# A change to a kernel

A Trainium2 kernel in raw Bass. Each change is traced through the code before it is run; then its result is given, and at the end why.

## The inputs

The reference program's inputs, by name, type and shape:

~~~text
L0_attn_x: float32 [4, 1024, 256]
L0_attn_W_kvd: float32 [256, 64]
L0_attn_b_kvd: float32 [64]
L0_attn_W_ku: float32 [64, 2048]
L0_attn_b_ku: float32 [2048]
L0_attn_W_vu: float32 [64, 2048]
L0_attn_b_vu: float32 [2048]
L0_attn_W_kr: float32 [64, 1024]
L0_attn_b_kr: float32 [1024]
L0_attn_W_qd: float32 [256, 192]
L0_attn_b_qd: float32 [192]
L0_attn_W_qu: float32 [192, 2048]
L0_attn_b_qu: float32 [2048]
L0_attn_W_qr: float32 [192, 1024]
L0_attn_b_qr: float32 [1024]
L0_attn_W_o: float32 [2048, 256]
L0_attn_b_o: float32 [256]
L0_ffn_weight: float32 [256, 256]
L0_ffn_bias: float32 [256]
~~~

## The kernel

This version passes the check below. Parts that the changes do not touch are left out, as marked.

~~~python
from contextlib import ExitStack
import numpy as np
import concourse.bass as bass
from concourse import mybir
F32 = mybir.dt.float32
F32R = mybir.dt.float32r
BF16 = mybir.dt.bfloat16
ACT = mybir.ActivationFunctionType
ALU = mybir.AluOpType
AX = mybir.AxisListType
ds = bass.ds
P = 128
NB, SEQ, HID = 4, 1024, 256
NH, HD, RD = 16, 128, 64
KVC, QC = 64, 192
NT = SEQ // P
HALF = SEQ // 2
PAIRS = NH // 2
SCALE = float(np.float32(1.0 / np.sqrt(HD + RD)))
EPS = 1e-5
MASKED = 1.0e30
LONG_SHORT = tuple((NT - 1 - n, n) for n in range(NT // 2))
BLOCKS = len(LONG_SHORT)
SCORE_ITEMS = 4
DRAIN = 3
GROUPS = 5
KEY_CHUNKS = {qt: [(c, max(256, min(HALF, (qt + 1) * P - c))) for c in range(0, (qt + 1) * P, HALF)] for qt in range(NT)}
KEY_CHUNKS[4] = [(0, 384), (384, 256)]
KEY_COLUMN = {qt: P if qt == 4 else 0 for qt in range(NT)}
assert all((long + 2) // 2 + (short + 2) // 2 == GROUPS for long, short in LONG_SHORT)
ROPE_K, QUERY_X, QUERY_Y = range(3)
PROJ_ITEMS = 3
ROPE_OPS, HI_OPS = 10, 4
LN_STEPS = 9
PROLOGUE = (("transpose", 0), ("transpose", 1), ("down", 0), ("down", 1), ("project", ROPE_K), ("project", QUERY_X),
            ("project", QUERY_Y), ("linear", 0), ("linear", 1), ("natural", 0), ("natural", 1))
NEXT_PAIR = {(0, 0): [("project", ROPE_K)], (0, 3): [("project", QUERY_X), ("project", QUERY_Y)]}
Y_BLOCK = 0
END = SCORE_ITEMS
NEXT_READY = {(1, 3): [("transpose", 0)], (2, 1): [("transpose", 1)], (2, 3): [("down", 0)], (3, 1): [("down", 1)],
              (5, 3): [("linear", 0)], (6, 3): [("linear", 1)], (7, 3): [("natural", 0)], (7, END): [("natural", 1)]}
MIDDLE, NEXT_BATCH, FINAL = range(3)
def to_project(kind, n, x):
    return [] if kind == FINAL and n >= BLOCKS else NEXT_PAIR.get((n % BLOCKS, x), [])
def to_begin(kind, n, x):
    return NEXT_READY.get((n, x), []) if kind == NEXT_BATCH else []
def ring_items(kind):
    items = []
    for n in range(2 * BLOCKS):
        for x in (*range(SCORE_ITEMS), END):
            if x != END:
                items.append(("score", x, n))
            items += [(what, k, n) for what, k in to_project(kind, n, x) + to_begin(kind, n, x)]
    return items
RING_ITEMS = {kind: ring_items(kind) for kind in (MIDDLE, NEXT_BATCH, FINAL)}
STEP_ITEMS = BLOCKS * SCORE_ITEMS + PROJ_ITEMS
BATCH_ITEMS = PAIRS * STEP_ITEMS + len(PROLOGUE) - PROJ_ITEMS
assert STEP_ITEMS * 2 == len(RING_ITEMS[MIDDLE]) and BATCH_ITEMS % 2 == 0
assert BATCH_ITEMS == (PAIRS // 2 - 1) * len(RING_ITEMS[MIDDLE]) + len(RING_ITEMS[NEXT_BATCH])
WQ = 2 * 2 * P
WK = P
WP_COLS = 2 * WQ + 2 * WK
WV_COLS = 2 * 2 * HID
def build(nc, x, W_kvd, b_kvd, W_ku, b_ku, W_vu, b_vu, W_kr, b_kr, W_qd, b_qd, W_qu, b_qu, W_qr, b_qr,
          W_o, b_o, W_ffn, b_ffn, cos_t, sin_t, out):
    wp_dram = nc.dram_tensor("wp_scratch", (PAIRS, P, WP_COLS), F32R).ap()
    wv_dram = nc.dram_tensor("wv_scratch", (PAIRS, P, WV_COLS), F32R).ap()
    with ExitStack() as ctx:
        def sb(name, shape, dt=F32):
            return ctx.enter_context(nc.sbuf_tensor(name, shape, dt))
        T = dict(
            ident=sb("ident", [P, P]),
            ident_bf=sb("ident_bf", [P, P], BF16),
            mask_bf=sb("mask_bf", [P, P], BF16),
            cos=sb("cos", [P, SEQ]), sin=sb("sin", [P, SEQ]),
            w_down=sb("w_down", [P, 2, QC + KVC]), b_down=sb("b_down", [P, 2]),
            ffn_t=sb("ffn_t", [P, 2, HID]),
            bias_out=sb("bias_out", [P, HID]),
# ... lines 79 to 89 left out
def prepare(nc, T, x, W_kvd, b_kvd, W_ku, b_ku, W_vu, b_vu, W_kr, b_kr, W_qd, b_qd, W_qu, b_qu, W_qr, b_qr,
            W_o, b_o, W_ffn, b_ffn, cos_t, sin_t, wp_dram, wv_dram):
    with ExitStack() as ctx:
        ctx.enter_context(nc.allow_non_contiguous_dma(reason="biases as columns: a few thousand elements, once"))
        def sb(name, shape, dt=F32):
            return ctx.enter_context(nc.sbuf_tensor(name, shape, dt))
        def sem(name):
            return ctx.enter_context(nc.semaphore(name))
# ... lines 98 to 108 left out
        QA, QB, VU, KU = (slice(i * P, (i + 1) * P) for i in range(4))
        KU_BKU = slice(3 * P + 64, 4 * P + 1)
# ... lines 111 to 120 left out
        turn_ps = [ctx.enter_context(nc.psum_tensor(f"turn_ps{i}", [P, 2, 4 * P], F32)) for i in range(2)]
        fold_ps = ctx.enter_context(nc.psum_tensor("fold_ps", [P, 2, 512], F32))
        bias_ps = ctx.enter_context(nc.psum_tensor("bias_ps", [P, 512], F32))
        ffn_ps = ctx.enter_context(nc.psum_tensor("ffn_ps", [P, 512], F32))
# ... lines 125 to 136 left out
        CONST_DMAS = 2 + 2 + 3 + 2 + 1 + 4
        WHOLE_DMAS = 3 + 3 + 2 + 1
        TURN_DMAS = 4
        TURNS = PAIRS // 2
        AHEAD = 2
# ... lines 142 to 144 left out
            def load(turn):
                heads = ds(turn * (4 * HD), 4 * HD)
                for to, source in ((qu_a, W_qu[0:P, heads]), (qu_b, W_qu[P:QC, heads]), (ku, W_ku[:, heads]), (vu, W_vu[:, heads])):
                    sp.dma_start(to[:, :], source).then_inc(turn_loaded, 16)
            def store(p, i):
                sp.wait_ge(lo_ready, p * 3 + (3 + 3 * AHEAD))
                sp.dma_start(wp_dram[ds(p, 1)].rearrange("a p c -> p (a c)").bitcast(F32), wp_parts[i][:, :].bitcast(F32)).then_inc(parts_stored[i], 16)
                sp.dma_start(wv_dram[ds(p, 1)].rearrange("a p c -> p (a c)").bitcast(F32),
                             wv_parts[i][:, :, :, :].rearrange("p a b c -> p (a b c)").bitcast(F32)).then_inc(parts_stored[i], 16)
# ... lines 154 to 179 left out
            def load(to, source):
                pool.dma_start(to, source).then_inc(const_loaded, 16)
# ... lines 182 to 199 left out
        def _(pe):
            def turn(i, g):
                for h in range(2):
                    columns = slice((i * 2 + h) * HD, (i * 2 + h + 1) * HD)
                    to = turn_ps[i][:, h, :]
                    if h == 0 and i == 0:
                        pe.wait_ge(turn_loaded, g * (16 * TURN_DMAS) + 16 * TURN_DMAS)
                    pe.transpose(to[:, QA], qu_a[:, columns], ident[:, :])
# ... lines 208 to 240 left out
            def load(to, source):
                act.dma_start(to, source).then_inc(whole_loaded, 16)
# ... lines 243 to 328 left out
def wq_flat(w):
    return w[:, :, :, :].rearrange("p a b c -> p (a b c)")
class LayerNorm:
    def __init__(self, T, x_loaded, ln_step, root_ready, xn_ready):
        self.T, self.x_loaded, self.ln_step, self.root_ready, self.xn_ready = T, x_loaded, ln_step, root_ready, xn_ready
# ... lines 334 to 351 left out
    def square_root(self, act, b):
        act.wait_ge(self.ln_step, b * LN_STEPS + 4)
        act.activation(self.T["root"][:, :], self.T["var_eps"][:, :], ACT.Sqrt).then_inc(self.root_ready, 1)
# ... lines 355 to 372 left out
def layer(nc, T, x, wp_dram, wv_dram, out):
    with ExitStack() as ctx:
        def sb(name, shape, dt=F32):
            return ctx.enter_context(nc.sbuf_tensor(name, shape, dt))
        def sem(name):
            return ctx.enter_context(nc.semaphore(name))
# ... lines 379 to 404 left out
        ring = [ctx.enter_context(nc.psum_tensor(f"ring{i}", [P, SEQ], F32)) for i in range(2)]
        turn = [ctx.enter_context(nc.psum_tensor(f"turn{i}", [P, 512], F32)) for i in range(2)]
        u_ps = ctx.enter_context(nc.psum_tensor("u_ps", [P, 512], F32))
        o_ps = ctx.enter_context(nc.psum_tensor("o_ps", [P, 2, HID], F32))
# ... lines 409 to 426 left out
        SPREAD_DMAS = 4
        SWAP_DMAS = 4
        class At:
            def __init__(self, b, j, kind=MIDDLE, first=False):
                self.b = b
                self.kind, self.first = kind, first
                self.opening = first and isinstance(b, int) and b == 0
                self.item = b * BATCH_ITEMS + j * (2 * STEP_ITEMS) + len(PROLOGUE)
                self.pair = j * 2
                self.step = b * PAIRS + j * 2
                self.block = b * (PAIRS * BLOCKS) + j * (2 * BLOCKS)
                self.blocks = 2 * BLOCKS + (DRAIN if kind == FINAL else 0)
            def has(self, n):
                return n < 2 * BLOCKS and (n >= 0 or not self.opening)
            def next_pair(self, n):
                return 0 if self.kind == NEXT_BATCH and n >= BLOCKS else self.pair + n // BLOCKS + 1
            def has_next(self, n):
                return n < 2 * BLOCKS and not (self.kind == FINAL and n >= BLOCKS)
        def item_of(at, entry):
            return RING_ITEMS[at.kind].index(entry)
        def slot_of(i):
            return (len(PROLOGUE) + i) % 2
        def half_tiles(k):
            return slice(k * NT // 2, (k + 1) * NT // 2)
        def natural_columns(slot):
            return ring[slot][:, 0:NT // 2 * P].rearrange("p (t c) -> p t c", c=P)
        def groups_of(n):
            return [(w, qt, kt, min(2, qt + 1 - kt)) for w, qt in enumerate(LONG_SHORT[n % BLOCKS])
                    for kt in range(0, qt + 1, 2)]
        def probs_of(n, w, h):
            long, short = LONG_SHORT[n % BLOCKS]
            return probs[n % 2][h][:, (long + 1) * P * w:][:, 0:((long, short)[w] + 1) * P]
        def rope(engine, m, slot, steps=range(ROPE_OPS)):
            x_rows, y_rows, rows = slice(64, P), slice(0, 64), slice(0, P)
            cos, sin = T["cos"], T["sin"]
            for n in steps:
                if not (isinstance(m, int) and m == 0 and n == 0):
                    engine.wait_ge(rope_step, m * ROPE_OPS + n)
                if n == 0:
# ... lines 466 to 483 left out
        def low_keys(engine, m, slot):
            for h, rows in ((1, slice(0, 64)), (0, slice(64, P))):
                engine.wait_ge(hi_step, m * HI_OPS + 2 - h)
                engine.tensor_tensor(k_lo[slot][h][rows, :], k_rope[rows, :], k_hi[slot][h][rows, :].bitcast(F32),
                                     ALU.subtract).then_inc(k_lo_ready, 1)
        @block.sync
        def _(sp):
            def swap(m, which):
                if which == 0:
                    sp.wait_ge(evacuated, m * PROJ_ITEMS + ROPE_K + 1)
                else:
                    sp.wait_ge(evacuated, m * PROJ_ITEMS + PROJ_ITEMS)
                    sp.wait_ge(rope_step, m * ROPE_OPS + 3)
                for rows, source in ((0, k_rope if which == 0 else q_y), (64, k_rope if which == 0 else q_x)):
                    for a, b in ((rows, rows + 32), (rows + 32, rows)):
                        sp.dma_start(swapped[a:a + 32, :], source[b:b + 32, :]).then_inc(swap_done, 16)
            def load_wp(pair, projected=None):
                if projected is not None:
                    sp.wait_ge(ring_full, projected)
                sp.dma_start(wp[:, :].bitcast(F32), wp_dram[ds(pair, 1)].rearrange("a p c -> p (a c)").bitcast(F32)).then_inc(wp_loaded, 16)
            def load_wv(pair, slot, blocks_done=None):
                if blocks_done is not None:
                    sp.wait_ge(acc_ready, blocks_done * 2)
                sp.dma_start(wv[slot][:, :, :, :].rearrange("p a b c -> p (a b c)").bitcast(F32),
                             wv_dram[ds(pair, 1)].rearrange("a p c -> p (a c)").bitcast(F32)).then_inc(wv_loaded, 16)
            def stack(b):
                sp.wait_ge(down_lo, b * 2 + 2)
                for rows, part in ((slice(0, 64), qb_kv_hi), (slice(64, P), qb_kv_lo)):
                    sp.dma_start(kv_stack[rows, :].bitcast(F32), part[64:P, :].bitcast(F32)).then_inc(stacked, 16)
                    sp.dma_start(qb_stack[rows, :].bitcast(F32), part[0:64, :].bitcast(F32)).then_inc(stacked, 16)
            def spread_keys(slot, blocks_done=None):
                if blocks_done is not None:
                    sp.wait_ge(min_ready, blocks_done * SCORE_ITEMS)
                for keys, part in ((k_hi[slot], qb_kv_hi), (k_lo[slot], qb_kv_lo)):
                    sp.dma_start(keys[0][0:64, :].bitcast(F32), part[64:P, :].bitcast(F32)).then_inc(keys_spread[slot], 16)
                    sp.dma_start(keys[1][64:P, :].bitcast(F32), part[64:P, :].bitcast(F32)).then_inc(keys_spread[slot], 16)
            def store(b):
                sp.wait_ge(acc_ready, (b + 1) * (PAIRS * BLOCKS * 2))
                sp.dma_start(out[ds(b, 1)].rearrange("a (t p) d -> p (a t) d", p=P), acc[:, :, :]).then_inc(stored, 16)
            def double_step(at):
                for slot in range(2):
                    n = slot * BLOCKS
                    if not at.has_next(n):
                        continue
                    m = at.step + slot + 1
                    if at.kind == NEXT_BATCH and slot == 1:
                        stack(at.b + 1)
                        spread_keys(0, at.block + BLOCKS)
                    if not at.opening and at.first and slot == 0:
                        spread_keys(1, at.block)
                    swap(m, 0)
                    swap(m, 1)
                    if not at.opening and at.first and slot == 0:
                        store(at.b - 1)
                    if not (at.kind == FINAL):
                        after = 0 if at.kind == NEXT_BATCH and slot == 0 else 1 if at.kind == NEXT_BATCH else at.pair + slot + 2
                        load_wp(after, at.item + item_of(at, ("project", QUERY_Y, n + Y_BLOCK)) + 1)
                    load_wv(at.next_pair(n), 1 - slot, None if at.opening and slot == 0 else at.block + n)
            load_wp(0)
            load_wv(0, 0)
# ... lines 544 to 561 left out
        def _(pool):
            def load_x(b):
                pool.dma_start(x_sb[:, :, :], x[ds(b, 1)].rearrange("a (t p) d -> p (a t) d", p=P)).then_inc(x_loaded, 16)
            def residual(b):
                if not isinstance(b, int):
                    pool.wait_ge(xn_ready, b)
                for t in range(NT):
                    pool.tensor_tensor(x_sb[:, t, :], x_sb[:, t, :], T["bias_out"][:, :], ALU.add).then_inc(residual_ready, 1)
            def double_step(at):
                for slot in range(2):
                    if at.kind == NEXT_BATCH and slot == 1:
                        residual(at.b + 1)
                    if at.has_next(slot * BLOCKS):
                        rope(pool, at.step + slot + 1, 1 - slot, range(0, 3))
                        low_keys(pool, at.step + slot + 1, 1 - slot)
                        rope(pool, at.step + slot + 1, 1 - slot, range(3, ROPE_OPS))
            def load_next_x(b):
                pool.wait_ge(acc_ready, b * (PAIRS * BLOCKS * 2) + BLOCKS * 2)
                load_x(b + 1)
# ... lines 581 to 592 left out
        def _(act):
            def leave(what, k, item, slot, b, pair):
# ... lines 595 to 607 left out
                else:
                    act.activation((k_rope, q_x, q_y)[k][:, :], full, ACT.Identity,
                                   bias=bias_p[:, ds(pair, 1), k]).then_inc(evacuated, 1)
            def upcoming(at, n, x):
                if not at.has(n):
                    return
                for what, k in to_begin(at.kind, n, x):
                    item = item_of(at, (what, k, n))
                    leave(what, k, at.item + item, slot_of(item), at.b + 1, None)
            def evacuate(at, n, k):
                if not at.has_next(n):
                    return
                item = item_of(at, ("project", k, n))
                leave("project", k, at.item + item, slot_of(item), None, at.next_pair(n))
            def natural_high(b):
                act.wait_ge(nat_left, b * 2 + 2)
                act.activation(kv_nat[:, :, 0:KVC], nat_full, ACT.Identity).then_inc(nat_hi, 1)
            def high_keys_of(m, slot):
                act.wait_ge(rope_step, m * ROPE_OPS + 3)
                for h, rows in ((1, slice(0, 64)), (0, slice(64, P))):
                    act.activation(k_hi[slot][h][rows, :], k_rope[rows, :], ACT.Identity).then_inc(hi_step, 1)
            def high_queries_of(m, h, slot):
                act.wait_ge(rope_step, m * ROPE_OPS + 7 + h)
                act.activation(q_hi[slot][h][:, :], (q_x, q_y)[h][:, :], ACT.Identity).then_inc(hi_step, 1)
            def high_keys(at, n):
                if at.has_next(n):
                    high_keys_of(at.step + n // BLOCKS + 1, 1 - n // BLOCKS)
            def high_queries(at, n, h):
                if at.has_next(n):
                    high_queries_of(at.step + n // BLOCKS + 1, h, 1 - n // BLOCKS)
            def exponent(at, n, x):
                if not at.has(n):
                    return
                h, w = divmod(x, 2)
                act.wait_ge(min_ready, (at.block + n) * SCORE_ITEMS + x + 1)
                p = probs_of(n, w, h)
                r = (n * SCORE_ITEMS + x) % 8
                act.activation(p, p, ACT.Exp, scale=-1.0, bias=row_min[:, r:r + 1],
                               accum_out=row_sum[:, n % 4, w, h:h + 1]).then_inc(exp_ready, 1)
            def turned_high(at, n, g):
                if not at.has(n):
                    return
                width, r = groups_of(n)[g][3] * 2 * P, n * GROUPS + g
                act.wait_ge(turn_full, (at.block + n) * GROUPS + g + 1)
                act.activation(probs_hi[:, r % 4, 0:width], turn[r % 2][:, 0:width], ACT.Identity).then_inc(turned_hi, 1)
            def u_high(at, n, w):
                if at.has(n):
                    act.wait_ge(u_full, (at.block + n) * 2 + w + 1)
                    act.activation(u_hi[w][:, :], u_ps[:, 0:2 * P], ACT.Identity).then_inc(u_hi_ready, 1)
                if at.first and (n, w) == (-1, 1):
                    natural_high(at.b)
            def u_again(at, n, w):
                if not at.has(n):
                    return
                act.wait_ge(u_hi_ready, (at.block + n) * 2 + w + 1)
                act.activation(u_pair[w][64:P, :], u_hi[w][0:64, :].bitcast(F32), ACT.Identity).then_inc(u_copied, 1)
            def double_step(at):
                for n in range(at.blocks):
# ... lines 666 to 669 left out
                        exponent(at, n, 0)
                        u_again(at, n - 2, 1)
                        turned_high(at, n - 1, 2)
                        turned_high(at, n - 1, 3)
                        u_high(at, n - 1, 0)
                        turned_high(at, n - 1, 4)
                        u_again(at, n - 1, 0)
                        exponent(at, n, 1)
                        exponent(at, n, 2)
                        evacuate(at, n, QUERY_X)
                        exponent(at, n, 3)
                        turned_high(at, n, 0)
                        turned_high(at, n, 1)
                        evacuate(at, n, QUERY_Y)
                        high_keys(at, n)
                        u_high(at, n - 1, 1)
                        turned_high(at, n, 2)
                        u_again(at, n - 1, 1)
                    elif n % BLOCKS == 1:
                        exponent(at, n, 0)
                        exponent(at, n, 1)
                        turned_high(at, n - 1, 3)
                        exponent(at, n, 2)
                        turned_high(at, n - 1, 4)
                        u_high(at, n - 1, 0)
                        exponent(at, n, 3)
                        upcoming(at, n, 3)
                        u_again(at, n - 1, 0)
                        turned_high(at, n, 0)
                        turned_high(at, n, 1)
                        u_high(at, n - 1, 1)
                    elif n % BLOCKS == 2:
                        exponent(at, n, 0)
                        u_again(at, n - 2, 1)
                        turned_high(at, n - 1, 2)
                        upcoming(at, n, 1)
                        turned_high(at, n - 1, 3)
                        exponent(at, n, 1)
                        exponent(at, n, 2)
                        exponent(at, n, 3)
                        upcoming(at, n, 3)
                        turned_high(at, n - 1, 4)
                        turned_high(at, n, 0)
                        u_high(at, n - 1, 0)
                        high_queries(at, n, 0)
                        turned_high(at, n, 1)
                        u_again(at, n - 1, 0)
                        u_high(at, n - 1, 1)
                        high_queries(at, n, 1)
                        turned_high(at, n, 2)
                        u_again(at, n - 1, 1)
                    else:
                        exponent(at, n, 0)
                        turned_high(at, n - 1, 3)
                        exponent(at, n, 1)
                        upcoming(at, n, 1)
                        u_high(at, n - 1, 0)
                        exponent(at, n, 2)
                        turned_high(at, n - 1, 4)
                        exponent(at, n, 3)
                        upcoming(at, n, 3)
                        u_again(at, n - 1, 0)
                        turned_high(at, n, 0)
                        upcoming(at, n, END)
                    if at.kind == NEXT_BATCH and n == 0:
                        layernorm.square_root(act, at.b)
            for item, (what, k) in enumerate(PROLOGUE):
                leave(what, k, item, item % 2, 0, 0)
                if (what, k) == ("project", QUERY_Y):
                    high_keys_of(0, 0)
                if (what, k) == ("linear", 1):
                    high_queries_of(0, 0, 0)
                    high_queries_of(0, 1, 0)
            double_step(At(0, 0, first=True))
            with act.Fori(0, NB - 1) as b:
                with act.Fori(1, PAIRS // 2 - 1) as j:
                    double_step(At(b, j))
                double_step(At(b, PAIRS // 2 - 1, NEXT_BATCH))
                double_step(At(b + 1, 0, first=True))
            with act.Fori(1, PAIRS // 2 - 1) as j:
                double_step(At(NB - 1, j))
            double_step(At(NB - 1, PAIRS // 2 - 1, FINAL))
        @block.vector
        def _(dve):
            def leave(what, k, item, slot, b):
                if what == "down":
                    dve.wait_ge(down_hi, b * 2 + k + 1)
                    dve.tensor_tensor((qa_lo, qb_kv_lo)[k][:, :], (down_a, down_b)[k], (qa_hi, qb_kv_hi)[k][:, :].bitcast(F32),
                                      ALU.subtract).then_inc(down_lo, 1)
                elif what == "natural":
                    if not isinstance(b, int) and k == 0:
                        dve.wait_ge(min_ready, b * (PAIRS * BLOCKS * SCORE_ITEMS))
                    dve.wait_ge(ring_full, item + 1)
                    dve.tensor_tensor(c_t[:, half_tiles(k), :], natural_columns(slot)[:, :, KVC:KVC + NH],
                                      T["c0"][:, :].unsqueeze(1).to_broadcast([P, NT // 2, NH]), ALU.add).then_inc(c_ready, 1)
                elif what == "linear":
                    dve.wait_ge(residual_ready, b * NT + NT)
                    dve.wait_ge(ring_full, item + 1)
                    some = half_tiles(k)
                    dve.tensor_tensor(x_sb[:, some, :], ring[slot][:, :].rearrange("p (t n) -> p t n", n=HID), x_sb[:, some, :],
                                      ALU.add).then_inc(linear_ready, 1)
            def upcoming(at, n, x):
                if not at.has(n):
                    return
                for what, k in to_begin(at.kind, n, x):
                    item = item_of(at, (what, k, n))
                    leave(what, k, at.item + item, slot_of(item), at.b + 1)
            def natural_low(b):
                dve.wait_ge(nat_hi, b + 1)
                dve.tensor_tensor(kv_nat[:, :, KVC:2 * KVC], nat_full, kv_nat[:, :, 0:KVC].bitcast(F32), ALU.subtract).then_inc(nat_ready, 1)
            def ln_moments_next(at, n):
                if at.kind == NEXT_BATCH and n < BLOCKS:
                    layernorm.moments(dve, at.b)
            def ln_normalize_next(at, n):
                if at.kind == NEXT_BATCH and n < BLOCKS:
                    layernorm.normalize(dve, at.b)
            def minimum(at, n, x):
# ... lines 787 to 790 left out
                item, keys, r = item_of(at, ("score", x, n)), (qt + 1) * P, (n * SCORE_ITEMS + x) % 8
                if at.first and n == 0 and x == 0:
                    dve.wait_ge(c_ready, at.b * 2 + 2)
                dve.wait_ge(ring_full, at.item + item + 1)
# ... lines 795 to 797 left out
            def turned_low(at, n, g):
                if not at.has(n):
                    return
                width, r = groups_of(n)[g][3] * 2 * P, n * GROUPS + g
                dve.wait_ge(turned_hi, (at.block + n) * GROUPS + g + 1)
                dve.tensor_tensor(probs_lo[:, r % 4, 0:width], turn[r % 2][:, 0:width],
                                  probs_hi[:, r % 4, 0:width].bitcast(F32), ALU.subtract).then_inc(turned_ready, 1)
            def u_low(at, n, w):
                if at.has(n):
                    dve.wait_ge(u_hi_ready, (at.block + n) * 2 + w + 1)
                    dve.tensor_tensor(u_pair[w][0:64, :], u_ps[0:64, 0:2 * P], u_hi[w][0:64, :].bitcast(F32), ALU.subtract).then_inc(u_ready, 1)
                if at.first and (n, w) == (-1, 1):
                    natural_low(at.b)
            def invert_sums(at, n):
                if not at.has(n):
                    return
                dve.wait_ge(exp_ready, (at.block + n + 1) * SCORE_ITEMS)
                dve.reciprocal(row_inv[:, n % 4, :, :], row_sum[:, n % 4, :, :]).then_inc(inv_ready, 1)
            def accumulate(at, n, w, h):
# ... lines 817 to 820 left out
                if h == 0:
                    if at.first and 0 <= n < BLOCKS:
                        start = x_sb
                        if (n, w) == (0, 0):
# ... lines 825 to 833 left out
            def double_step(at):
                for n in range(at.blocks):
# ... lines 836 to 856 left out
                    elif n % BLOCKS == 1:
# ... lines 858 to 868 left out
                        minimum(at, n, 3)
                        upcoming(at, n, 3)
                        turned_low(at, n - 1, 4)
                        invert_sums(at, n - 1)
                    elif n % BLOCKS == 2:
                        minimum(at, n, 0)
                        u_low(at, n - 2, 0)
                        minimum(at, n, 1)
                        upcoming(at, n, 1)
                        turned_low(at, n - 1, 0)
                        turned_low(at, n - 1, 1)
# ... lines 880 to 884 left out
                        minimum(at, n, 3)
                        upcoming(at, n, 3)
                        turned_low(at, n - 1, 3)
                        accumulate(at, n - 2, 1, 0)
# ... lines 889 to 891 left out
                    else:
# ... lines 893 to 903 left out
                        turned_low(at, n - 1, 3)
                        upcoming(at, n, 1)
                        minimum(at, n, 3)
                        upcoming(at, n, 3)
                        u_low(at, n - 1, 0)
                        accumulate(at, n - 2, 1, 1)
                        turned_low(at, n - 1, 4)
                        upcoming(at, n, END)
            for item, (what, k) in enumerate(PROLOGUE):
                leave(what, k, item, item % 2, 0)
# ... lines 914 to 930 left out
        def _(pe):
# ... lines 932 to 944 left out
            def slot_left(at, item):
                if item >= 2:
                    what, k, n = RING_ITEMS[at.kind][item - 2]
                    wait_read(what, k, at.b + 1, at.step + n // BLOCKS + 1, at.block + n)
                elif at.first:
                    what, k = PROLOGUE[item - 2]
                    wait_read(what, k, at.b, None, None)
                else:
                    wait_read("score", SCORE_ITEMS - 2 + item, None, None, at.block - 1)
            def fill(what, k, slot, b, step, first_pair):
                to = ring[slot]
                if what == "transpose":
                    if k == 0 and not isinstance(b, int):
                        pe.wait_ge(xn_ready, b)
                    for t in range(NT):
                        mm = pe.transpose(to[:, t * P:(t + 1) * P], xn[:, t, k * P:(k + 1) * P], ident[:, :])
                elif what == "down":
                    if k == 0:
                        pe.wait_ge(xnt_ready, b * 2 + 2)
                    for half in range(2):
                        tokens = slice(half * HALF, (half + 1) * HALF)
                        for kc in range(2):
                            mm = pe.matmul(to[:, tokens], w_down[:, kc, k * P:(k + 1) * P], xn_t[:, kc, tokens],
                                           start=(kc == 0), stop=(kc == 1))
                elif what == "linear":
                    for t in range(NT // 2):
                        tokens = slice((k * NT // 2 + t) * P, (k * NT // 2 + t + 1) * P)
                        for kc in range(2):
                            mm = pe.matmul(to[:, t * HID:(t + 1) * HID], xn_t[:, kc, tokens], T["ffn_t"][:, kc, :],
                                           start=(kc == 0), stop=(kc == 1))
                elif what == "natural":
                    if k == 0:
                        pe.wait_ge(down_ready, b * 2 + 2)
                    for t in range(NT // 2):
                        tokens = slice((k * NT // 2 + t) * P, (k * NT // 2 + t + 1) * P)
                        pe.matmul(to[:, t * P:t * P + KVC + NH], down_b[:, tokens], T["nat_wc"][:, :], start=True, stop=False)
                        mm = pe.matmul(to[:, t * P + KVC:t * P + KVC + NH], down_a[:, tokens], T["wc_a"][:, :], start=False, stop=True)
                else:
                    if k == 0:
                        if first_pair:
                            pe.wait_ge(stacked, b * (16 * SPREAD_DMAS) + 16 * SPREAD_DMAS)
                        pe.wait_ge(wp_loaded, step * 16 + 16)
                    for c in range(2):
                        tokens = slice(c * HALF, (c + 1) * HALF)
                        if k == ROPE_K:
                            hi, lo = (wp[:, 2 * WQ + part * WK:][:, 0:P] for part in range(2))
                            passes = ((hi, kv_stack), (lo, kv_stack))
                        else:
                            h = k - QUERY_X
                            (a_hi, b_hi), (a_lo, b_lo) = (
                                [wp[:, part * WQ + (h * 2 + rows) * P:][:, 0:P] for rows in range(2)] for part in range(2))
                            passes = ((a_hi, qa_hi), (a_hi, qa_lo), (a_lo, qa_hi), (b_hi, qb_stack), (b_lo, qb_stack))
                        for n, (w, moving) in enumerate(passes):
                            mm = pe.matmul(to[:, tokens], w, moving[:, tokens], start=(n == 0), stop=(n == len(passes) - 1))
                mm.then_inc(ring_full, 1)
            def upcoming(at, n, x):
                if not at.has(n):
                    return
                for what, k in to_begin(at.kind, n, x):
                    item = item_of(at, (what, k, n))
                    slot_left(at, item)
                    fill(what, k, slot_of(item), at.b + 1, at.step + n // BLOCKS + 1, False)
            def project(at, n, k):
                if not at.has_next(n):
                    return
                item = item_of(at, ("project", k, n))
                slot_left(at, item)
                fill("project", k, slot_of(item), at.b + 1, at.step + n // BLOCKS + 1, at.kind == NEXT_BATCH and n >= BLOCKS)
            def mask(at, n, x, opens=False):
                if not at.has(n):
                    return
                qt, item = LONG_SHORT[n % BLOCKS][x % 2], item_of(at, ("score", x, n))
                if opens:
                    slot_left(at, item)
                pe.matmul(ring[slot_of(item)][:, KEY_COLUMN[qt] + qt * P:KEY_COLUMN[qt] + (qt + 1) * P], ident_bf[:, :], mask_bf[:, :],
                          start=True, stop=False, skip_group_check=True)
            def scores(at, n, x, c, opens=False):
                if not at.has(n):
                    return
                h, w = divmod(x, 2)
                qt, slot, item = LONG_SHORT[n % BLOCKS][w], n // BLOCKS, item_of(at, ("score", x, n))
                if opens:
                    slot_left(at, item)
                queries = slice(qt * P, (qt + 1) * P)
                qh, ql = q_hi[slot][h][:, queries], q_lo[slot][h][:, queries]
                kh, kl = k_hi[slot][h], k_lo[slot][h]
                first_key, width = KEY_CHUNKS[qt][c]
                keys = slice(first_key, first_key + width)
                to = ring[slot_of(item)][:, KEY_COLUMN[qt]:][:, keys]
                masked = c == len(KEY_CHUNKS[qt]) - 1
                pe.matmul(to, qh, kh[:, keys], start=not masked, stop=False, skip_group_check=masked)
                pe.matmul(to, qh, kl[:, keys], start=False, stop=False, skip_group_check=masked)
                mm = pe.matmul(to, ql, kh[:, keys], start=False, stop=True, skip_group_check=masked)
                if masked:
                    mm.then_inc(ring_full, 1)
            def turn_group(at, n, g):
                if not at.has(n):
                    return
                w, qt, first_kt, tiles = groups_of(n)[g]
                r = n * GROUPS + g
                if first_kt == 0:
                    pe.wait_ge(exp_ready, (at.block + n) * SCORE_ITEMS + 3 + w)
                if not (at.opening and n == 0 and g < 2):
                    pe.wait_ge(turned_ready, (at.block + n) * GROUPS + g - 1)
                for t in range(tiles):
                    for h in range(2):
                        kt = first_kt + t
                        mm = pe.transpose(turn[r % 2][:, (2 * t + h) * P:(2 * t + h + 1) * P],
                                          probs_of(n, w, h)[:, kt * P:(kt + 1) * P], ident[:, :])
                mm.then_inc(turn_full, 1)
            def weigh_group(at, n, g):
                if not at.has(n):
                    return
                w, qt, first_kt, tiles = groups_of(n)[g]
                r = n * GROUPS + g
                if at.first and n == 0 and g == 0:
                    pe.wait_ge(nat_ready, at.b + 1)
                if first_kt == 0 and not (at.opening and n == 0 and w == 0):
                    pe.wait_ge(u_ready, (at.block + n) * 2 + w)
                pe.wait_ge(turned_ready, (at.block + n) * GROUPS + g + 1)
                for t in range(tiles):
                    kt, cols = first_kt + t, slice(t * 2 * P, (t + 1) * 2 * P)
                    pe.matmul(u_ps[:, 0:2 * P], kv_nat[:, kt, :], probs_hi[:, r % 4, cols], start=(kt == 0), stop=False)
                    mm = pe.matmul(u_ps[:, 0:2 * P], kv_nat[:, kt, :], probs_lo[:, r % 4, cols], start=False, stop=(kt == qt))
                if kt == qt:
                    mm.then_inc(u_full, 1)
            def output(at, n, w):
                if not at.has(n):
                    return
                count = (at.block + n) * 2 + w
                slot = n // BLOCKS % 2
                if n % BLOCKS == 0 and w == 0:
                    pe.wait_ge(wv_loaded, (at.step + n // BLOCKS) * 16 + 16)
                pe.wait_ge(u_ready, count + 1)
                pe.wait_ge(u_copied, count + 1)
                if not (at.opening and n == 0 and w == 0):
                    pe.wait_ge(acc_ready, count)
                for h in range(2):
                    head = slice(h * P, (h + 1) * P)
                    pe.matmul(o_ps[:, h, :], u_hi[w][:, head], wv[slot][:, h, 0, :], start=True, stop=False)
                    mm = pe.matmul(o_ps[:, h, :], u_pair[w][:, head], wv[slot][:, h, 1, :], start=False, stop=True)
                mm.then_inc(o_full, 1)
            def head_ready(at, n, h):
                if not at.has(n):
                    return
                step, slot = at.step + n // BLOCKS, n // BLOCKS
                if at.first and h == 0:
                    pe.wait_ge(keys_spread[slot], at.b * (16 * SPREAD_DMAS) + 16 * SPREAD_DMAS)
                pe.wait_ge(rope_step, step * ROPE_OPS + ROPE_OPS - 1 + h)
                pe.wait_ge(hi_step, step * HI_OPS + HI_OPS - 1 + h)
                pe.wait_ge(k_lo_ready, step * 2 + 2)
            def double_step(at):
                for n in range(at.blocks):
                    if n % BLOCKS == 0:
                        mask(at, n, 0, opens=True)
                        head_ready(at, n, 0)
                        scores(at, n, 0, 0)
                        scores(at, n, 0, 1)
                        turn_group(at, n - 1, 0)
                        project(at, n, ROPE_K)
                        weigh_group(at, n - 2, 3)
                        turn_group(at, n - 1, 1)
                        mask(at, n, 1, opens=True)
                        weigh_group(at, n - 2, 4)
                        scores(at, n, 1, 0)
                        turn_group(at, n - 1, 2)
                        mask(at, n, 2, opens=True)
                        head_ready(at, n, 1)
                        scores(at, n, 2, 0)
                        scores(at, n, 2, 1)
                        turn_group(at, n - 1, 3)
                        mask(at, n, 3, opens=True)
                        weigh_group(at, n - 1, 0)
                        weigh_group(at, n - 1, 1)
                        output(at, n - 2, 0)
                        weigh_group(at, n - 1, 2)
                        scores(at, n, 3, 0)
                        turn_group(at, n - 1, 4)
                        project(at, n, QUERY_X)
                        project(at, n, QUERY_Y)
                        turn_group(at, n, 0)
                        turn_group(at, n, 1)
                    elif n % BLOCKS == 1:
                        mask(at, n, 0, opens=True)
                        scores(at, n, 0, 0)
                        weigh_group(at, n - 2, 3)
                        output(at, n - 3, 1)
                        scores(at, n, 0, 1)
                        weigh_group(at, n - 2, 4)
                        turn_group(at, n - 1, 2)
                        mask(at, n, 1, opens=True)
                        scores(at, n, 1, 0)
                        output(at, n - 2, 0)
                        turn_group(at, n - 1, 3)
                        mask(at, n, 2, opens=True)
                        mask(at, n, 3, opens=True)
                        scores(at, n, 2, 0)
                        scores(at, n, 2, 1)
                        weigh_group(at, n - 1, 0)
                        output(at, n - 2, 1)
                        weigh_group(at, n - 1, 1)
                        scores(at, n, 3, 0)
                        turn_group(at, n - 1, 4)
                        upcoming(at, n, 3)
                    elif n % BLOCKS == 2:
                        mask(at, n, 0, opens=True)
                        scores(at, n, 0, 0)
                        scores(at, n, 0, 1)
                        weigh_group(at, n - 2, 2)
                        weigh_group(at, n - 2, 3)
                        turn_group(at, n - 1, 0)
                        mask(at, n, 1, opens=True)
                        scores(at, n, 1, 0)
                        upcoming(at, n, 1)
                        turn_group(at, n - 1, 1)
                        mask(at, n, 2, opens=True)
                        scores(at, n, 2, 0)
                        weigh_group(at, n - 2, 4)
                        output(at, n - 2, 0)
                        scores(at, n, 2, 1)
                        turn_group(at, n - 1, 2)
                        mask(at, n, 3, opens=True)
                        turn_group(at, n - 1, 3)
                        weigh_group(at, n - 1, 0)
                        weigh_group(at, n - 1, 1)
                        scores(at, n, 3, 0)
                        upcoming(at, n, 3)
                    else:
                        scores(at, n, 0, 0, opens=True)
                        output(at, n - 3, 1)
                        turn_group(at, n - 2, 4)
                        mask(at, n, 0)
                        mask(at, n, 1, opens=True)
                        turn_group(at, n - 1, 0)
                        weigh_group(at, n - 2, 2)
                        scores(at, n, 0, 1)
                        weigh_group(at, n - 2, 3)
                        scores(at, n, 1, 0)
                        upcoming(at, n, 1)
                        turn_group(at, n - 1, 1)
                        mask(at, n, 2, opens=True)
                        scores(at, n, 2, 0)
                        weigh_group(at, n - 2, 4)
                        turn_group(at, n - 1, 2)
                        output(at, n - 2, 0)
                        scores(at, n, 2, 1)
                        turn_group(at, n - 1, 3)
                        mask(at, n, 3, opens=True)
                        weigh_group(at, n - 1, 0)
                        scores(at, n, 3, 0)
                        output(at, n - 2, 1)
                        weigh_group(at, n - 1, 1)
                        weigh_group(at, n - 1, 2)
                        turn_group(at, n - 1, 4)
                        upcoming(at, n, 3)
                        upcoming(at, n, END)
            for item, (what, k) in enumerate(PROLOGUE):
                if item >= 2:
                    wait_read(*PROLOGUE[item - 2], 0, 0, None)
                fill(what, k, item % 2, 0, 0, True)
            double_step(At(0, 0, first=True))
            with pe.Fori(0, NB - 1) as b:
                with pe.Fori(1, PAIRS // 2 - 1) as j:
                    double_step(At(b, j))
                double_step(At(b, PAIRS // 2 - 1, NEXT_BATCH))
                double_step(At(b + 1, 0, first=True))
            with pe.Fori(1, PAIRS // 2 - 1) as j:
                double_step(At(NB - 1, j))
            double_step(At(NB - 1, PAIRS // 2 - 1, FINAL))
_INS = ["L0_attn_x", "L0_attn_W_kvd", "L0_attn_b_kvd", "L0_attn_W_ku", "L0_attn_b_ku", "L0_attn_W_vu", "L0_attn_b_vu",
        "L0_attn_W_kr", "L0_attn_b_kr", "L0_attn_W_qd", "L0_attn_b_qd", "L0_attn_W_qu", "L0_attn_b_qu", "L0_attn_W_qr",
        "L0_attn_b_qr", "L0_attn_W_o", "L0_attn_b_o", "L0_ffn_weight", "L0_ffn_bias"]
def rope_tables():
    steps = np.arange(0, RD, 2, dtype=np.float32) / np.float32(RD)
    inv_freq = np.float32(1.0) / np.power(np.float32(10000.0), steps, dtype=np.float32)
    angle = np.arange(SEQ, dtype=np.float32)[None, :] * inv_freq[:, None]
    cos, sin = np.cos(angle), np.sin(angle)
    return np.concatenate([cos] * 4, 0), np.concatenate([-sin, sin, -sin, sin], 0)
def kernel(**inputs):
    import concourse.bacc as bacc
    from concourse.bass_utils import run_bass_kernel_spmd
    nc = bacc.Bacc("TRN2", target_bir_lowering=False, num_devices=1)
    arrays, args = {}, []
    cos_t, sin_t = rope_tables()
    given = [(name, inputs[name]) for name in _INS] + [("cos", cos_t), ("sin", sin_t)]
    for name, a in given:
        a = np.ascontiguousarray(a)
        arrays[f"in_{name}"] = a
        args.append(nc.dram_tensor(f"in_{name}", a.shape, mybir.dt.from_np(a.dtype), kind="ExternalInput").ap())
    out = nc.dram_tensor("out_0", (NB, SEQ, HID), F32, kind="ExternalOutput").ap()
    build(nc, *args, out)
    r = run_bass_kernel_spmd(nc, [arrays], core_ids=[0])
    return r.results[0]["out_0"]
~~~

## The check

Each version is built for the chip and then run in the instruction-level simulator with its race detector on. The run must end, and the outputs must be finite and agree with the reference within bounds. A version can fail by a data race, a semaphore race, a deadlock, NaN or inf, wrong values, a read of memory that it has not written, or a refusal by the build. The simulator fills memory that was never written with NaN and refuses most reads of bytes that still belong to an earlier tile.

## Change 1, to the kernel above

~~~diff
--- before.py
+++ after.py
@@ -22,6 +22,7 @@
 LONG_SHORT = tuple((NT - 1 - n, n) for n in range(NT // 2))
 BLOCKS = len(LONG_SHORT)
 SCORE_ITEMS = 4
+SCORED_FIRST = ((0, 0), (3, 0))
 DRAIN = 3
 GROUPS = 5
 KEY_CHUNKS = {qt: [(c, max(256, min(HALF, (qt + 1) * P - c))) for c in range(0, (qt + 1) * P, HALF)] for qt in range(NT)}
@@ -720,9 +721,9 @@
                         u_again(at, n - 1, 1)
                     else:
                         exponent(at, n, 0)
+                        upcoming(at, n, 1)
                         turned_high(at, n - 1, 3)
                         exponent(at, n, 1)
-                        upcoming(at, n, 1)
                         u_high(at, n - 1, 0)
                         exponent(at, n, 2)
                         turned_high(at, n - 1, 4)
@@ -1010,20 +1011,20 @@
                 item = item_of(at, ("project", k, n))
                 slot_left(at, item)
                 fill("project", k, slot_of(item), at.b + 1, at.step + n // BLOCKS + 1, at.kind == NEXT_BATCH and n >= BLOCKS)
-            def mask(at, n, x, opens=False):
+            def mask(at, n, x):
                 if not at.has(n):
                     return
                 qt, item = LONG_SHORT[n % BLOCKS][x % 2], item_of(at, ("score", x, n))
-                if opens:
+                if (n % BLOCKS, x) not in SCORED_FIRST:
                     slot_left(at, item)
                 pe.matmul(ring[slot_of(item)][:, KEY_COLUMN[qt] + qt * P:KEY_COLUMN[qt] + (qt + 1) * P], ident_bf[:, :], mask_bf[:, :],
                           start=True, stop=False, skip_group_check=True)
-            def scores(at, n, x, c, opens=False):
+            def scores(at, n, x, c):
                 if not at.has(n):
                     return
                 h, w = divmod(x, 2)
                 qt, slot, item = LONG_SHORT[n % BLOCKS][w], n // BLOCKS, item_of(at, ("score", x, n))
-                if opens:
+                if c == 0 and (n % BLOCKS, x) in SCORED_FIRST:
                     slot_left(at, item)
                 queries = slice(qt * P, (qt + 1) * P)
                 qh, ql = q_hi[slot][h][:, queries], q_lo[slot][h][:, queries]
@@ -1037,8 +1038,10 @@
                 mm = pe.matmul(to, ql, kh[:, keys], start=False, stop=True, skip_group_check=masked)
                 if masked:
                     mm.then_inc(ring_full, 1)
-            def turn_group(at, n, g):
-                if not at.has(n):
+            def turn_group(at, n, g, *masked):
+                if not at.has(n):
+                    for block_n, x in masked:
+                        mask(at, block_n, x)
                     return
                 w, qt, first_kt, tiles = groups_of(n)[g]
                 r = n * GROUPS + g
@@ -1049,6 +1052,9 @@
                 for t in range(tiles):
                     for h in range(2):
                         kt = first_kt + t
+                        if (t, h) == (tiles - 1, 1):
+                            for block_n, x in masked:
+                                mask(at, block_n, x)
                         mm = pe.transpose(turn[r % 2][:, (2 * t + h) * P:(2 * t + h + 1) * P],
                                           probs_of(n, w, h)[:, kt * P:(kt + 1) * P], ident[:, :])
                 mm.then_inc(turn_full, 1)
@@ -1096,24 +1102,20 @@
             def double_step(at):
                 for n in range(at.blocks):
                     if n % BLOCKS == 0:
-                        mask(at, n, 0, opens=True)
                         head_ready(at, n, 0)
                         scores(at, n, 0, 0)
+                        turn_group(at, n - 1, 0, (n, 0))
                         scores(at, n, 0, 1)
-                        turn_group(at, n - 1, 0)
                         project(at, n, ROPE_K)
                         weigh_group(at, n - 2, 3)
-                        turn_group(at, n - 1, 1)
-                        mask(at, n, 1, opens=True)
+                        turn_group(at, n - 1, 1, (n, 1))
                         weigh_group(at, n - 2, 4)
                         scores(at, n, 1, 0)
-                        turn_group(at, n - 1, 2)
-                        mask(at, n, 2, opens=True)
+                        turn_group(at, n - 1, 2, (n, 2))
                         head_ready(at, n, 1)
                         scores(at, n, 2, 0)
                         scores(at, n, 2, 1)
-                        turn_group(at, n - 1, 3)
-                        mask(at, n, 3, opens=True)
+                        turn_group(at, n - 1, 3, (n, 3))
                         weigh_group(at, n - 1, 0)
                         weigh_group(at, n - 1, 1)
                         output(at, n - 2, 0)
@@ -1123,21 +1125,17 @@
                         project(at, n, QUERY_X)
                         project(at, n, QUERY_Y)
                         turn_group(at, n, 0)
-                        turn_group(at, n, 1)
+                        turn_group(at, n, 1, (n + 1, 0))
                     elif n % BLOCKS == 1:
-                        mask(at, n, 0, opens=True)
                         scores(at, n, 0, 0)
                         weigh_group(at, n - 2, 3)
                         output(at, n - 3, 1)
                         scores(at, n, 0, 1)
                         weigh_group(at, n - 2, 4)
-                        turn_group(at, n - 1, 2)
-                        mask(at, n, 1, opens=True)
+                        turn_group(at, n - 1, 2, (n, 1))
                         scores(at, n, 1, 0)
                         output(at, n - 2, 0)
-                        turn_group(at, n - 1, 3)
-                        mask(at, n, 2, opens=True)
-                        mask(at, n, 3, opens=True)
+                        turn_group(at, n - 1, 3, (n, 2), (n, 3))
                         scores(at, n, 2, 0)
                         scores(at, n, 2, 1)
                         weigh_group(at, n - 1, 0)
@@ -1147,49 +1145,42 @@
                         turn_group(at, n - 1, 4)
                         upcoming(at, n, 3)
                     elif n % BLOCKS == 2:
-                        mask(at, n, 0, opens=True)
+                        mask(at, n, 0)
                         scores(at, n, 0, 0)
                         scores(at, n, 0, 1)
                         weigh_group(at, n - 2, 2)
                         weigh_group(at, n - 2, 3)
-                        turn_group(at, n - 1, 0)
-                        mask(at, n, 1, opens=True)
+                        turn_group(at, n - 1, 0, (n, 1))
                         scores(at, n, 1, 0)
                         upcoming(at, n, 1)
-                        turn_group(at, n - 1, 1)
-                        mask(at, n, 2, opens=True)
+                        turn_group(at, n - 1, 1, (n, 2))
                         scores(at, n, 2, 0)
                         weigh_group(at, n - 2, 4)
                         output(at, n - 2, 0)
                         scores(at, n, 2, 1)
                         turn_group(at, n - 1, 2)
-                        mask(at, n, 3, opens=True)
-                        turn_group(at, n - 1, 3)
+                        turn_group(at, n - 1, 3, (n, 3))
                         weigh_group(at, n - 1, 0)
                         weigh_group(at, n - 1, 1)
                         scores(at, n, 3, 0)
                         upcoming(at, n, 3)
                     else:
-                        scores(at, n, 0, 0, opens=True)
+                        scores(at, n, 0, 0)
                         output(at, n - 3, 1)
-                        turn_group(at, n - 2, 4)
-                        mask(at, n, 0)
-                        mask(at, n, 1, opens=True)
-                        turn_group(at, n - 1, 0)
+                        turn_group(at, n - 2, 4, (n, 0))
+                        turn_group(at, n - 1, 0, (n, 1))
                         weigh_group(at, n - 2, 2)
                         scores(at, n, 0, 1)
                         weigh_group(at, n - 2, 3)
                         scores(at, n, 1, 0)
                         upcoming(at, n, 1)
-                        turn_group(at, n - 1, 1)
-                        mask(at, n, 2, opens=True)
+                        turn_group(at, n - 1, 1, (n, 2))
                         scores(at, n, 2, 0)
                         weigh_group(at, n - 2, 4)
                         turn_group(at, n - 1, 2)
                         output(at, n - 2, 0)
                         scores(at, n, 2, 1)
-                        turn_group(at, n - 1, 3)
-                        mask(at, n, 3, opens=True)
+                        turn_group(at, n - 1, 3, (n, 3))
                         weigh_group(at, n - 1, 0)
                         scores(at, n, 3, 0)
                         output(at, n - 2, 1)
~~~

### Trace

1. Hunks, in order.
- `SCORED_FIRST = ((0, 0), (3, 0))`: new build-time constant.
- ACT, branch `n % BLOCKS == 3`: `upcoming(at, n, 1)` moves ahead of `turned_high(at, n - 1, 3)`.
- `mask` and `scores` lose `opens`; `slot_left` is chosen from `SCORED_FIRST`.
- `turn_group` takes `*masked` and emits those masks before its last transpose, or directly when `at.has(n)` is false.
- PE `double_step`: masks move into turn groups. In branch 0, `turn_group(n-1, 0)` moves ahead of `scores(n, 0, 1)`, and `mask(n+1, 0)` moves to the end of block 0.
- Touched: PSUM `ring` and `turn`; waits on whatever `wait_read` uses; the time of `turn_full` and `ring_full`. No buffer or semaphore is added.

2. Is every score masked and opened exactly once? Branch 0 gives (n,0) to (n,3). Branch 1 gives (n,1), (n,2), (n,3), with (n,0) coming from block 0's `turn_group(at, n, 1, (n + 1, 0))`. Branch 2 has a plain `mask(at, n, 0)` and three folded ones. Branch 3 folds all four. `slot_left` runs in `mask`, except for (0,0) and (3,0), where `c == 0 and (n % BLOCKS, x) in SCORED_FIRST` runs it in the first matmul. One opening each.

3. Do PSUM bits survive the score-first order? For n=0, x=0: qt=7, chunks (0,512) and (512,512), mask at columns 896:1024. `scores(n,0,0)` has `start=not masked`, true, in bank 0. The mask has start=True in bank 1, and chunk 1 then uses start=False. For n=3: qt=4, KEY_COLUMN 128; chunk 0 fills columns 128:512 of bank 0, the mask is at 640:768 and chunk 1 at 512:768, both bank 1. The Trainium skill's PSUM page says `first_mm` clears bits over its own 2 KiB bank only, so neither opening clears the other's partial sums. In both branches the mask precedes `scores(n,0,1)`. The short rows (qt 0 to 3) have one masked chunk, and each `scores(n,1,0)` follows its mask.

4. Does a mask between two transposes disturb the turn bank? The transposes write `turn[r % 2]`, the mask writes `ring`: separate tensors and banks. `mm` is assigned by the last transpose after the mask, so `mm.then_inc(turn_full, 1)` still sits on it. The skill's TensorE page has matmuls complete in program order, so the count also covers the earlier transposes.

5. Boundaries. In the opening step, n=0, `at.has(-1)` is false, so the masks are emitted by the early-return loop. In FINAL, n=8, `turn_group(7, 0, (8, 0))` runs and `mask(8)` returns at `if not at.has(n)` before `item_of`. At n=8 `turn_group(8, 1, (9, 0))` emits nothing. For n=4, `mask(5,0)` exists. No bad index.

6. The real change in ordering: a `slot_left` wait now stands before the `turn_full` increment of its group. That is a cycle if the awaited read lies, directly or through a chain, behind `turned_high` of that group. MIDDLE item numbers: block 0 is s0=0, K=1, s1=2, s2=3, s3=4, X=5, Y=6; block 1 is 7 to 10; block 2 is 11 to 14; block 3 is 15 to 18. Each opens on item minus two. `wait_read` is left out; score items are taken as released by the DVE minimum.

7. End of block 0: turn(n,1) awaits X (item 7 minus 2). ACT runs `evacuate(at, n, QUERY_X)` before `turned_high(at, n, 1)`. Block 1: turn(n-1,2) awaits Y; ACT runs `evacuate(at, n, QUERY_Y)` before `turned_high(at, n, 2)`. turn(n-1,3) awaits minima 0 and 1 of n; ACT has `exponent(at, n, 1)` before `turned_high(at, n - 1, 3)`, and that exponent waits for the minimum, so DVE cannot hold it behind the corresponding `turned_low`. All three are free. In FINAL, without projections, n=5 awaits s2 and s3 of n=4; those minima feed exponents that precede the same turns.

8. Block 2. turn(n-1,0) awaits s3 of the previous block; in NEXT_BATCH, transpose 0 (n=2) or linear 0 (n=6). ACT runs `upcoming(at, n, 3)` before `turned_high(at, n, 0)` in block 1, and DVE runs its own there, before any visible `turned_low` of that block's groups. turn(n-1,1) awaits minimum 0, or minimum 1 at NEXT_BATCH n=2 because transpose 1 intervenes. DVE prints `minimum(at, n, 0)`, `u_low(at, n - 2, 0)`, `minimum(at, n, 1)` ahead of `turned_low(at, n - 1, 0)`. The `u_low` needs weigh(n-2,3), which PE issues earlier. turn(n-1,3) awaits s1, or transpose 1; ACT's `upcoming(at, n, 1)` precedes `turned_high(at, n - 1, 3)`. No cycle.

9. Block 3. turn(n-2,4) carries a mask without a wait. turn(n-1,0) awaits s3 of the previous block, or down 0 / linear 1 in NEXT_BATCH; the `upcoming(at, n, 3)` calls of block 2 precede `turned_high(at, n, 0)` on ACT, and on DVE stand right after `minimum(at, n, 3)`. turn(n-1,3) at NEXT_BATCH n=3: items s0, s1, down 1, s2, s3, so s3 awaits down 1. In the old ACT order `turned_high(n-1,3)` stood before that evacuation, a certain cycle; the ACT hunk reverses it. Its `ring_full` comes from PE's `upcoming(at, n, 1)`, which precedes turn(n-1,1) and needs only minimum 0 and older groups.

10. Yet DVE keeps `turned_low(at, n - 1, 3)` before `upcoming(at, n, 1)`. Would that stall down 1? DVE's "down" reads `(down_a, down_b)[k]`, not `ring[slot]`, so the ring slot is not released by that instruction on the printed evidence. The exact semaphore in `wait_read` is unseen. For other steps s3 awaits minimum 1; only minimum 3 is printed after `turned_low(n-1,3)`, so minimum 1 is earlier on DVE.

11. Remaining folded waits: block 0 turn(n-1,1) awaits minimum(n,0), turn(n-1,2) awaits K, turn(n-1,3) awaits minimum(n,1). The K evacuation is not printed after `exponent(at, n, 0)`, so it lies in the omitted head of that branch, ahead of `turned_high(n-1,2)`. The DVE order of branch 0 is left out, so minima 0 and 1 against `turned_low(n-1,1)` and `(n-1,3)` cannot be confirmed. The same goes for block 3's turn(n-1,1) at NEXT_BATCH n=3, which awaits minimum 1. There minimum 0 is already needed by PE's `upcoming` before that turn.

12. Early turn(n-1,0) in block 0, before `scores(n,0,1)`: it needs exp of items 0 to 2 of n-1 and `turned_ready` through (n-2,3). Both come from block 3's code on ACT and DVE, independent of the new score. No cycle.

13. Weighing: bank openings, item counts and semaphore totals hold. The riskiest access is the mask of (3,3) in NEXT_BATCH, held by down 1 inside turn(2,3); the moved ACT `upcoming(at, n, 1)` closes it. What remains is a possible deadlock in unseen DVE order, not shown by any printed line. The forecast is a pass.

Verdict before the run: it passes the check (chance of passing: 81 in 100).

### Result

The version passed the check. It also gave the right result on a Trainium2 chip.

## Why change 1 passed

A near version deadlocked:

~~~text
DeadlockException: Deadlock detected!
simulate(): machine quiescent with 12 timeline(s) still parked — deadlock:
  Core 0: PE waits for ACT, ACT waits for PE.
  The program has branches, so an instruction said to be still to come may never run.
  Core 0: PE is stuck at I-10256 (Matmult, kernel.py:1020): down_ready (Sem129) is 3 and must be >= 4. ACT I-2849 (Activation, kernel.py:603) adds 1 on each pass of its loop, and ACT is stuck in that loop at I-2909; 1 more instruction would add to it.
[cut]
~~~

From that version to this one:

~~~diff
--- before.py
+++ after.py
@@ -722,7 +722,7 @@
                     else:
                         exponent(at, n, 0)
+                        upcoming(at, n, 1)
                         turned_high(at, n - 1, 3)
                         exponent(at, n, 1)
-                        upcoming(at, n, 1)
                         u_high(at, n - 1, 0)
                         exponent(at, n, 2)
~~~

The fragile place is block 3 of the `NEXT_BATCH` step. The items of n=3 run s0, s1, down 1, s2, s3, so `slot_left` for (3,3) waits for down 1 to be read. The change writes `turn_group(at, n - 1, 3, (n, 3))`. Its loop issues that mask, with its wait, before the last transpose, which carries `mm.then_inc(turn_full, 1)`. ACT's `turned_high(at, n - 1, 3)` waits on that increment. ACT must therefore evacuate down 1 first, and `upcoming(at, n, 1)` now stands ahead of `turned_high(at, n - 1, 3)`.

The near version differs only in that line's place. Its message has PE stuck at a Matmult (likely the mask) with `down_ready` at 3, needing 4: two from the first batch, one from down 0, and down 1 missing. ACT is the engine that adds to it and is stuck at I-2909, likely `turned_high(at, n - 1, 3)`; the message does not name that pair.

In the kernel before the change, `mask(at, n, 3, opens=True)` followed the whole `turn_group(at, n - 1, 3)`, so `turn_full` rose before the wait and the late `upcoming` was harmless.

The deciding rule comes from code and message: a wait placed before an increment must not depend on work queued behind that increment's waiter.

The trace in hindsight. The forecast was right, and step 9 decided it: it numbered the items, found down 1 behind (3,3), and called the old ACT order a cycle, which the near run shows.

One step is false. Step 11 says "turn(n-1,2) awaits K" and that turn(n-1,1) "awaits minimum(n,0)"; in `FINAL` at n=4 there are no projections, so they await minimum(4,0) and s3 of block 3.

Step 10 rested on the left-out `wait_read`; the message names `down_ready`, raised by ACT, which settles that doubt about down 1. Steps 10 and 11 also leaned on unseen DVE order; the pass shows no deadlock there in the simulator.

To carry over. When a wait is moved ahead of an instruction that carries an increment, find which engine satisfies that wait and check that its queue does so before it waits on that increment, in every variant of the step, including the batch change and the last one.
